# A change to a kernel

A Trainium2 kernel in raw Bass. Each change is traced through the code before it is run; then its result is given, and at the end why.

## The inputs

From the reference program:

~~~python
kernel_name = 'mk_adj_ffn_d1_adj_256_5d840a'
~~~

The reference program's inputs, by name, type and shape:

~~~text
x: float32 [4096, 256]
adj: int32 [4096, 4096]
L0_gnn_W: float32 [4, 256, 64]
L0_gnn_a: float32 [4, 128, 1]
L0_ffn_ln1_w: float32 [256]
L0_ffn_ln2_w: float32 [256]
L0_ffn_wq: float32 [256, 256]
L0_ffn_wk: float32 [128, 256]
L0_ffn_wv: float32 [128, 256]
L0_ffn_wo: float32 [256, 256]
L0_ffn_router_w: float32 [8, 256]
L0_ffn_w1: float32 [8, 682, 256]
L0_ffn_w2: float32 [8, 256, 682]
L0_ffn_w3: float32 [8, 682, 256]
~~~

## The kernel

This version passes the check below. Parts that the changes do not touch are left out, as marked.

~~~python
from contextlib import ExitStack
import numpy as np
import concourse.bass as bass
from concourse import mybir
P = 128
N = 4096
C = 256
KC = C // P
NT = N // P
CH = 512
NC = N // CH
TPC = CH // P
H = 4
D = C // H
DA = D + 1
PARTS = 3
GW = PARTS * DA
KV = 2
VW = 2 * (D + 1)
QKW = 6 * P
# ... lines 21 to 29 left out
RANK = slice(0, E)
EDGES = slice(E, E + NC)
UPTO = slice(E + NC, E + NC + E * E)
SLOT = slice(E + NC + E * E, E + NC + E * E + SLOTS)
ROW = slice(E + NC + E * E + SLOTS, E + NC + E * E + SLOTS + 1)
# ... lines 35 to 46 left out
    def sb(self, name, shape, dt=F32):
        return self.ctx.enter_context(self.nc.sbuf_tensor(name, shape, dt))
# ... lines 49 to 51 left out
    def sem(self, name):
        if not self.sems:
            self.ctx.callback(self.clear)
        self.sems.append(self.nc.alloc_semaphore(name=name))
        return self.sems[-1]
# ... lines 57 to 59 left out
class Chain:
    def __init__(self, eng, sem):
        self.eng, self.sem, self.base, self.n = eng, sem, 0, 0
    def at(self, base):
        self.base, self.n = base, 0
    def step(self, ins):
        self.n += 1
        ins.then_inc(self.sem, 1)
        self.eng.wait_ge(self.sem, self.base + self.n)
def spread(ap, axis, count):
    ap = ap.unsqueeze(axis)
    shape = list(ap.shape)
    shape[axis] = count
    return ap.to_broadcast(shape)
def inverse_root(chain, v, root, y, t, roots_out, n):
    chain.eng.wait_ge(roots_out, n)
    chain.step(chain.eng.reciprocal(y, root))
    chain.step(chain.eng.tensor_tensor(t, y, y, ALU.mult))
    chain.step(chain.eng.tensor_tensor(t, t, v, ALU.mult))
    chain.step(chain.eng.tensor_scalar(t, t, -0.5, 1.5, ALU.mult, ALU.add))
    chain.step(chain.eng.tensor_tensor(y, y, t, ALU.mult))
def graph_prepare(nc, io, keep):
    with ExitStack() as ctx:
        m = Pool(nc, ctx)
        x = m.sb("gp_x", [P, NT, C])
        w = m.sb("gp_w", [P, KC, C + 2 * H])
        w_t = m.sb("gp_wt", [D, H, C])
        a_t = m.sb("gp_a", [D, 2 * H])
        ident = m.sb("gp_ident", [P, P])
        mean_of = m.sb("gp_ones", [P, P])
        st = m.sb("gp_stats", [P, NT, 6])
        mu = m.sb("gp_mu", [P, NT])
        var = m.sb("gp_var", [P, NT])
        tmp = m.sb("gp_tmp", [P, NT])
        root = m.sb("gp_root", [P, NT])
        rstd = m.sb("gp_rstd", [P, NT])
        xn = m.sb("gp_xn", [P, 2, C])
        xt = m.sb("gp_xt", [P, 2, KC, P])
        wh = m.sb("gp_wh", [P, NT, H, DA])
        rows = m.sb("gp_rows", [H, N])
        cm = m.sb("gp_cmax", [P, H])
        ca = m.sb("gp_call", [P, H])
        s2, s1 = keep.s2, keep.s1
        e2 = m.sb("gp_e2", [P, NT, H])
        f2 = m.sb("gp_f2", [P, NT, H])
        d2 = m.sb("gp_d2", [P, NT, H])
# ... lines 106 to 117 stand in the diff
        set_up = m.sem("gp_set_up")
        stats_done = m.sem("gp_stats_done")
        var_done = m.sem("gp_var_done")
        root_done = m.sem("gp_root_done")
        xn_done = m.sem("gp_xn_done")
        xn_turned = m.sem("gp_xn_turned")
        xt_kept = m.sem("gp_xt_kept")
        wh_done = m.sem("gp_wh_done")
        rows_done = m.sem("gp_rows_done")
        wh_kept = m.sem("gp_wh_kept")
        rows_kept = m.sem("gp_rows_kept")
        scores_kept = m.sem("gp_scores_kept")
        summed = m.sem("gp_summed")
        mean_kept = m.sem("gp_mean_kept")
        max_done = m.sem("gp_max_done")
        all_max = m.sem("gp_all_max")
        exps_in = m.sem("gp_exps_in")
        exps_done = m.sem("gp_exps_done")
        val_done = m.sem("gp_val_done")
        hi_done = m.sem("gp_hi_done")
        rest_done = m.sem("gp_rest_done")
        mid_done = m.sem("gp_mid_done")
# ... lines 140 to 150 stand in the diff
            sp.dma_start(ident[:], io["ident"]).then_inc(loaded, 16)
            sp.dma_start(mean_of[:], io["mean_of"]).then_inc(loaded, 16)
            sp.wait_ge(rows_kept, NT)
            sp.dma_start(io["s1_rows"], rows[:]).then_inc(stored, 16)
            sp.wait_ge(stored, 16)
        @block.tensor
        def _(pe):
            pe.wait_ge(loaded, 16 * LOADS)
            for k in range(KC):
                for h in range(H):
                    for s in range(2):
                        col = k * 2 * H + (1 - s) * H + h
                        last = pe.matmul(ps_m[:, col:col + 1], w_t[:, h, k * P:(k + 1) * P],
# ... lines 164 to 176 stand in the diff
                    pe.wait_ge(scores_kept, i * 2 + b)
                    for k in range(KC):
                        last = pe.matmul(ps_w[b][:, 0:C + H * 2], xt[:, b, k, :], w[:, k, :], start=k == 0, stop=k == KC - 1)
                    last.then_inc(wh_done, 1)
                    pe.wait_ge(rows_kept, i * 2 + b)
# ... lines 182 to 187 stand in the diff
            last.then_inc(summed, 1)
        @block.scalar
# ... lines 190 to 200 stand in the diff
                    act.activation(s2[:, bass.ds(i * 2 + b, 1), :], ps_w[b][:, C:C + H].unsqueeze(1), ACT.Copy)
# ... lines 202 to 249 stand in the diff
            dve.tensor_reduce(cm[:], s2[:].rearrange("p t h -> p h t"), AX.X, ALU.max).then_inc(max_done, 1)
            dve.wait_ge(all_max, 1)
            dve.tensor_tensor(d2[:], s2[:], spread(ca[:], 1, NT), ALU.subtract).then_inc(exps_in, 1)
            chain.step(dve.tensor_tensor(u[:], s1[:], spread(ca[:], 1, NT), ALU.add))
# ... lines 254 to 278 stand in the diff
    chain.step(dve.tensor_scalar(mu[:], mu[:], 0.5, None, ALU.mult))
    chain.step(dve.tensor_tensor(tmp[:], st[:, :, 1], st[:, :, 4], ALU.subtract))
    chain.step(dve.tensor_tensor(tmp[:], tmp[:], tmp[:], ALU.mult))
    chain.step(dve.tensor_tensor(var[:], st[:, :, 2], st[:, :, 5], ALU.add))
    chain.step(dve.tensor_scalar(var[:], var[:], 1.0 / C, None, ALU.mult))
    chain.step(dve.scalar_tensor_tensor(var[:], tmp[:], 0.25, var[:], ALU.mult, ALU.add))
    if raw_var is not None:
        chain.step(dve.tensor_copy(raw_var[:], var[:]))
    dve.tensor_scalar(var[:], var[:], 1e-5, None, ALU.add).then_inc(var_done, 1)
def graph_attention(nc, io, keep):
    QJ = N // 4
    NP2 = NT // 2
    STEPS = H * NP2
    MASKS = 4
    AHEAD = TPC
    with ExitStack() as ctx:
        m = Pool(nc, ctx)
        nat = m.sb("ga_nat", [P, 4, TPC, QJ], BF16)
        no_edge = m.sb("ga_no_edge", [P, NT, CH], BF16)
        identb = m.sb("ga_identb", [P, P], BF16)
        s1b = m.sb("ga_s1b", [P, H, CH])
        sign = m.sb("ga_sign", [P, 2, 2, CH], BF16)
        pos = m.sb("ga_pos", [P, MASKS, 2, CH], BF16)
        neg = m.sb("ga_neg", [P, MASKS, 2, CH], BF16)
        out = m.sb("ga_out", [P, TPC, C])
        xr = m.sb("ga_xr", [P, TPC, C])
        te = m.sb("ga_te", [P, TPC, DA])
        tf = m.sb("ga_tf", [P, TPC, DA])
        lone = m.sb("ga_lone", [P, TPC, 1])
        den = m.sb("ga_den", [P, TPC, 1])
        acc = [m.bank(f"ga_acc{b}", F32, TPC) for b in range(2)]
        ps_t = [acc[1][:, b * 512:(b + 1) * 512].bitcast(BF16) for b in range(AHEAD)]
        cast_in = m.sem("ga_cast_in")
        adj_in = [m.sem(f"ga_adj_in{q}") for q in range(4)]
        rows_in = [m.sem(f"ga_rows_in{h}") for h in range(H)]
        x_in = m.sem("ga_x_in")
        turned = m.sem("ga_turned")
# ... lines 316 to 325 left out
        COUNTED = TAIL - 1
        TAIL_AT = NP2 - TAIL
        @block.gpsimd
        def _(pool):
            pool.dma_start(identb[:], io["ident"]).then_inc(cast_in, 16)
            for q in range(4):
                pool.dma_start(nat[:, q], io["adj"][0:CH, q * QJ:(q + 1) * QJ].rearrange("(t p) j -> p t j", p=P)).then_inc(adj_in[q], 16)
            with pool.Fori(1, NC) as c:
                for q in range(4):
                    pool.wait_ge(turned, c * NP2 + ((q + 1) * (NP2 // 4) - NP2))
                    src = io["adj"][bass.ds(c * CH, CH), q * QJ:(q + 1) * QJ].rearrange("(t p) j -> p t j", p=P)
                    pool.dma_start(nat[:, q], src).then_inc(adj_in[q], 16)
        @block.sync
        def _(sp):
            def load_rows(c, h):
                sp.dma_start(s1b[:, h, :], io["s1_rows"][h, bass.ds(c * CH, CH)].partition_broadcast(P)).then_inc(rows_in[h], 16)
            def load_x(c):
                sp.dma_start(xr[:], io["x"][bass.ds(c * CH, CH), :].rearrange("(t p) f -> p t f", p=P)).then_inc(x_in, 16)
            def store(c):
                sp.wait_ge(steps, c * (H * COUNTED) + H * COUNTED)
                sp.dma_start(io["x1"][bass.ds(c * CH, CH), :].rearrange("(t p) f -> p t f", p=P), out[:]).then_inc(stored, 16)
# ... lines 347 to 349 left out
            with sp.Fori(0, NC - 1) as c:
# ... lines 351 to 358 left out
        def _(pe):
            pe.wait_ge(cast_in, 16)
            with pe.Fori(0, NC) as c:
                def turn(n):
                    q, k, b = n // (NP2 // 4), n % (NP2 // 4), n % AHEAD
                    if k == 0:
                        pe.wait_ge(adj_in[q], c * 16 + 16)
                    if n >= AHEAD:
                        pe.wait_ge(no_edge_kept[n % 2], c * (NP2 // 2) + (n - AHEAD) // 2 + 1)
                    for j in range(2):
                        for it in range(TPC):
                            last = pe.transpose(ps_t[b][:, j * CH + it * P:j * CH + (it + 1) * P],
                                                nat[:, q, it, (2 * k + j) * P:(2 * k + j + 1) * P], identb[:])
                    last.then_inc(turned, 1)
                pe.wait_ge(sums_read, c * H)
                for n in range(AHEAD):
                    turn(n)
                for h in range(H):
# ... lines 377 to 381 left out
                    for n in range(NP2):
                        if h == 0 and n + AHEAD < NP2:
                            turn(n + AHEAD)
                        step = h * NP2 + n
                        for r, (mask, ready, g) in enumerate(((pos, pos_done, keep.ge), (neg, neg_done, keep.gf))):
# ... lines 387 to 395 left out
        def _(act):
            with act.Fori(0, NC) as c:
                def keep_edges(n):
# ... lines 399 to 401 left out
                    act.activation(no_edge[:, 2 * n:2 * n + 2, :], ps_t[n % AHEAD].rearrange("p (j i) -> p j i", j=2), ACT.Relu,
# ... lines 403 to 415 left out
        def _(dve):
            with dve.Fori(0, NC) as c:
                def keep_edges(n):
                    dve.wait_ge(turned, c * NP2 + (n + 1))
                    dve.tensor_scalar(no_edge[:, 2 * n:2 * n + 2, :], ps_t[n % AHEAD].rearrange("p (j i) -> p j i", j=2), 0.0, None,
                                      ALU.is_le).then_inc(no_edge_kept[1], 1)
                def tail(h, k):
# ... lines 423 to 425 left out
                    def by(f):
                        return spread(f[:, bass.ds(c * TPC, TPC), h], 2, DA)
                    cols = slice(h * D, (h + 1) * D)
                    done = h * COUNTED + (k if k < 2 else k - 1)
                    if done > 0:
                        dve.wait_ge(steps, c * (H * COUNTED) + done)
# ... lines 432 to 444 left out
                    elif k == 5:
                        ins = dve.tensor_scalar(lone[:], te[:, :, D:DA], 0.0, None, ALU.is_equal)
                    elif k == 6:
                        ins = dve.tensor_tensor(den[:], te[:, :, D:DA], lone[:], ALU.add)
# ... lines 449 to 452 left out
                    elif k == 9:
                        ins = dve.tensor_tensor(tf[:, :, 0:D], lone[:].to_broadcast([P, TPC, D]), spread(keep.mean[:, cols], 1, TPC), ALU.mult)
                    elif k == 10:
                        ins = dve.tensor_tensor(te[:, :, 0:D], te[:, :, 0:D], tf[:, :, 0:D], ALU.add)
                    elif k == 11:
                        if h == 0:
                            dve.wait_ge(x_in, c * 16 + 16)
# ... lines 460 to 496 left out
        last = pe.matmul(out, ll, rh, start=False, stop=stop and k == n - 1, skip_group_check=shared)
    return last
def project_qkv(nc, io, keep):
    with ExitStack() as ctx:
# ... lines 501 to 504 left out
        wh = m.sb("pq_wh", [P, KC, QKW + P], F32R)
        wl = m.sb("pq_wl", [P, KC, QKW + P], F32R)
        ln1 = m.sb("pq_ln1", [P, KC])
        ident = m.sb("pq_ident", [P, P])
        trig = [m.sb(f"pq_trig{b}", [P, 2, CH]) for b in range(2)]
        st = m.sb("pq_stats", [P, NT, 6])
        mu = m.sb("pq_mu", [P, NT])
# ... lines 512 to 514 left out
        rstd = m.sb("pq_rstd", [P, NT])
# ... lines 516 to 523 left out
        ps_t = [m.bank(f"pq_ps_t{k}") for k in range(KC)]
# ... lines 525 to 527 left out
        loaded = m.sem("pq_loaded")
        x1_in = [m.sem(f"pq_x1_in{q}") for q in range(4)]
        trig_in = [m.sem(f"pq_trig_in{b}") for b in range(2)]
        wh_done = m.sem("pq_wh_done")
        wl_done = m.sem("pq_wl_done")
        dve_steps = m.sem("pq_dve_steps")
        stats_done = m.sem("pq_stats_done")
# ... lines 535 to 556 left out
        LOADS = 3
        MOVES = 6
        def run(eng, chunk):
            with eng.Fori(0, NC // 2 - 1) as pair:
                for b in range(2):
                    chunk(pair * 2 + b, b, pair, False)
            for b in range(2):
                chunk(NC - 2 + b, b, NC // 2 - 1, b == 1)
        @block.sync
        def _(sp):
            def load_trig(c, b):
                sp.dma_start(trig[b][:], io["trig"][:, :, bass.ds(c * CH, CH)]).then_inc(trig_in[b], 16)
            def chunk(c, b, pair, last):
# ... lines 570 to 573 left out
                at = bass.ds(c * CH, CH)
# ... lines 575 to 582 left out
                tiles = bass.ds(c * TPC, TPC)
                for g in range(KV):
                    sp.dma_start(io["va"][g, :, tiles, :], va[:, tiles, g, :].bitcast(F32)).then_inc(stored, 16)
            for q in range(4):
                sp.dma_start(y[:, 8 * q:8 * q + 8, :], io["x1"].rearrange("(t p) f -> p t f", p=P)[:, 8 * q:8 * q + 8, :]).then_inc(x1_in[q], 16)
                if q == 0:
                    sp.dma_start(raw[:], io["w_qkv"].rearrange("(k p) o -> p k o", p=P)).then_inc(loaded, 16)
                    sp.dma_start(ln1[:], io["ln1"]).then_inc(loaded, 16)
                    sp.dma_start(ident[:], io["ident"]).then_inc(loaded, 16)
            load_trig(0, 0)
            sp.wait_ge(ones_set, 2)
            run(sp, chunk)
# ... lines 595 to 598 left out
        def _(pool):
            pool.memset(va[:, :, :, D:DA].bitcast(F32), 1.0).then_inc(ones_set, 1)
            pool.memset(va[:, :, :, DA + D:VW].bitcast(F32), 0.0).then_inc(ones_set, 1)
            pool.wait_ge(ones_set, 2)
        @block.scalar
        def _(act):
            def high_part(c, b):
                act.wait_ge(turned, c + 1)
                for k in range(KC):
                    act.activation(hh[b][:, k, :], ps_t[k][:], ACT.Copy, scale=ln1[:, k:k + 1]).then_inc(hh_done, 1)
            def chunk(c, b, pair, last):
                act.wait_ge(moved[b], pair * (16 * MOVES))
                for j in range(3):
# ... lines 612 to 615 left out
                    act.activation(rh[b][:, j, :], ta[:, j, :], ACT.Copy).then_inc(rh_done, 1)
                act.wait_ge(v_done, c + 1)
                act.activation(va[:, bass.ds(c * TPC, TPC), :, 0:D].rearrange("p t g d -> p (t g) d"),
                               ps_v[:].rearrange("p (t g d) -> p (t g) d", g=KV, d=D), ACT.Copy).then_inc(vh_done, 1)
            act.wait_ge(loaded, 16 * LOADS)
            act.activation(wh[:], raw[:], ACT.Copy).then_inc(wh_done, 1)
# ... lines 622 to 626 left out
            run(act, chunk)
        @block.tensor
        def _(pe):
            def turn(c):
                pe.wait_ge(hn_done, c * TPC + TPC)
                for k in range(KC):
                    for it in range(TPC):
                        last = pe.transpose(ps_t[k][:, it * P:(it + 1) * P], hn[:, it, k * P:(k + 1) * P], ident[:])
                last.then_inc(turned, 1)
            def chunk(c, b, pair, last_chunk):
# ... lines 637 to 639 left out
                for j in range(3):
                    if j == 2 and not last_chunk:
                        turn(c + 1)
                    pe.wait_ge(tb_done, c * 3 + max(0, j - 1))
                    pe.wait_ge(ta_done, c * 3 + max(0, j - 1))
                    for s, ps in ((0, ps_a), (1, ps_b)):
                        col = slice((2 * j + s) * P, (2 * j + s + 1) * P)
# ... lines 647 to 655 left out
            pe.wait_ge(loaded, 16 * LOADS)
            pe.wait_ge(wh_done, 1)
# ... lines 658 to 661 left out
        def _(dve):
            chain = Chain(dve, dve_steps)
            def normalise(c):
                for it in range(TPC):
                    t = c * TPC + it
                    dve.tensor_scalar(hn[:, it:it + 1, :], y[:, bass.ds(t, 1), :], rstd[:, bass.ds(t, 1)], None, ALU.mult).then_inc(hn_done, 1)
            def low_part(c, b):
                for k in range(KC):
                    dve.wait_ge(hh_done, c * KC + (k + 1))
                    dve.scalar_tensor_tensor(hl[b][:, k, :], ps_t[k][:], ln1[:, k:k + 1], hh[b][:, k, :].bitcast(F32), ALU.mult,
                                             ALU.subtract).then_inc(hl_done, 1)
            def chunk(c, b, pair, last):
# ... lines 674 to 676 left out
                dve.wait_ge(trig_in[b], pair * 16 + 16)
                dve.wait_ge(moved[b], pair * (16 * MOVES))
                for j in range(3):
# ... lines 680 to 690 left out
                    dve.tensor_tensor(rl[b][:, j, :], ta[:, j, :], rh[b][:, j, :].bitcast(F32), ALU.subtract).then_inc(rl_done, 1)
                dve.wait_ge(vh_done, c + 1)
                vt = va[:, bass.ds(c * TPC, TPC), :, :].rearrange("p t g d -> p (t g) d")
                dve.tensor_tensor(vt[:, :, DA:DA + D], ps_v[:].rearrange("p (t g d) -> p (t g) d", g=KV, d=D),
                                  vt[:, :, 0:D].bitcast(F32), ALU.subtract).then_inc(vl_done, 1)
            dve.wait_ge(loaded, 16 * LOADS)
            dve.wait_ge(wh_done, 1)
            dve.tensor_tensor(wl[:], raw[:], wh[:].bitcast(F32), ALU.subtract).then_inc(wl_done, 1)
            for t in range(NT):
                if t % 8 == 0:
                    dve.wait_ge(x1_in[t // 8], 16)
                dve.bn_stats(st[:, t, :], y[:, t, :]).then_inc(stats_done, 1)
            dve.wait_ge(stats_done, NT)
# ... lines 704 to 708 left out
            with dve.Fori(0, NT // 4) as i:
                for b in range(4):
                    t = i * 4 + b
                    dve.tensor_scalar(y[:, bass.ds(t, 1), :], y[:, bass.ds(t, 1), :], mu[:, bass.ds(t, 1)], rstd[:, bass.ds(t, 1)],
                                      ALU.subtract, ALU.mult).then_inc(y_done, 1)
# ... lines 714 to 718 left out
def sequence_attention(nc, io, keep):
    with ExitStack() as ctx:
        m = Pool(nc, ctx)
        identb = m.sb("sa_identb", [P, P], BF16)
        ident = m.sb("sa_ident", [P, P])
# ... lines 724 to 790 left out
        def _(sp):
            sp.dma_start(ident[:], io["ident"]).then_inc(const_in, 16)
            sp.wait_ge(zeros_set, 1)
            with sp.Fori(0, KV) as g:
                for n, (c, b) in enumerate(ROUNDS):
# ... lines 796 to 798 left out
                    if n in BLANKED_AT:
                        at = g * (SLOTS * CH // KV) + BLANKED_AT.index(n) * BLANK
                        sp.dma_start(io["sorted_rows"][bass.ds(at, BLANK), :].rearrange("(p r) f -> p (r f)", p=P), zeros[:]).then_inc(blanked, 16)
# ... lines 802 to 805 left out
        def _(pool):
            pool.memset(onesf[:], 1.0).then_inc(ones_set, 1)
            pool.memset(zeros[:], 0.0).then_inc(zeros_set, 1)
            for tile, name in ((identb, "ident"), (late_k, "late_k"), (late_q, "late_q")):
                pool.dma_start(tile[:], io[name]).then_inc(cast_in, 16)
            with pool.Fori(0, KV) as g:
                rows = bass.ds(g * D, D)
                pool.wait_ge(p_used, g * SECOND)
                def load_kv(tiles, done):
                    at = slice(tiles.start * P, tiles.stop * P)
                    pool.dma_start(ks[0:D, at], io["k_high"][rows, at]).then_inc(done, 16)
                    pool.dma_start(ks[D:P, at], io["k_low"][rows, at]).then_inc(done, 16)
                    pool.dma_start(kb[0:D, at], io["k_high"][rows, at]).then_inc(done, 16)
                    pool.dma_start(va[:, tiles], io["va"][bass.ds(g, 1), :, tiles, :].rearrange("g p t d -> (g p) t d")).then_inc(done, 16)
# ... lines 820 to 910 left out
        def _(act):
            act.wait_ge(ones_set, 1)
            act.activation(ones[:], onesf[:, 0:DA], ACT.Copy).then_inc(ones_set, 1)
# ... lines 914 to 917 left out
            with act.Fori(0, KV) as g:
                def keep_shift(n):
                    act.wait_ge(spread_done, g * R + (n + 1))
                    act.wait_ge(p_used, g * SECOND + (second_before[n - 2] if n >= 3 else 0))
                    act.activation(qb[n % 3][D:DA, :], ps_m[D:DA, :], ACT.Copy).then_inc(shift_done, 1)
                def keep_sums(n):
                    act.wait_ge(p_used, g * SECOND + second_before[n + 1])
                    act.wait_ge(y_turned, g * R + n)
                    act.activation(ysb[:], ps_y[0:DA, :], ACT.Copy).then_inc(y_kept, 1)
# ... lines 927 to 930 left out
                def high_part(n, i):
# ... lines 932 to 934 left out
                    act.activation(ph[step % 3][:, lo:CH], ps_s[step % 3][:, lo:CH], ACT.Copy).then_inc(ph_done, 1)
# ... lines 936 to 946 left out
        def _(dve):
            dve.wait_ge(const_in, 16)
            with dve.Fori(0, KV) as g:
# ... lines 950 to 955 left out
                def shift(n):
# ... lines 957 to 962 left out
                    for it in range(TPC):
                        dve.tensor_scalar(dg[:, it, :], ident[:], m4[n % 2][:, it:it + 1], -1.0, ALU.mult, ALU.mult).then_inc(diag_done, 1)
                def finish(n):
                    dve.wait_ge(y_turned, g * R + (n + 1))
                    px = ps_x[:, 0:TPC * DA].rearrange("p (t d) -> p t d", d=DA)
                    dve.reciprocal(rec[:].unsqueeze(2), px[:, :, D:DA]).then_inc(rec_done, 1)
                    dve.wait_ge(rec_done, g * R + (n + 1))
                    dve.wait_ge(stored[n % 2], g * (8 * R) + 16 * (n // 2))
                    dve.tensor_tensor(yo[n % 2][:], px[:, :, 0:D], spread(rec[:], 2, D), ALU.mult).then_inc(y_done, 1)
                maxima(0, range(len(first[0])))
                shift(0)
                for n in range(R):
                    for i, (kt, lo) in enumerate(second[n]):
                        step = second_before[n] + i
                        dve.wait_ge(ph_done, g * SECOND + (step + 1))
                        dve.tensor_tensor(pl[step % 3][:, lo:CH], ps_s[step % 3][:, lo:CH], ph[step % 3][:, lo:CH].bitcast(F32),
                                          ALU.subtract).then_inc(pl_done, 1)
# ... lines 980 to 986 left out
def join_and_route(nc, io, keep):
    with ExitStack() as ctx:
        m = Pool(nc, ctx)
        y = keep.y
        ident = m.sb("jr_ident", [P, P])
# ... lines 992 to 999 left out
        before = m.sb("jr_before", [P, P], BF16)
# ... lines 1001 to 1030 left out
        ps_t = [[m.bank(f"jr_ps_t{b}{k}") for k in range(KC)] for b in range(2)]
# ... lines 1032 to 1034 left out
        loaded = m.sem("jr_loaded")
# ... lines 1036 to 1066 left out
        exps_done = m.sem("jr_exps_done")
# ... lines 1068 to 1070 left out
        LOADS = 5
        @block.sync
        def _(sp):
            sp.dma_start(wo[:], io["w_o"].rearrange("(k p) o -> p k o", p=P)).then_inc(loaded, 16)
            sp.dma_start(ident[:], io["ident"]).then_inc(loaded, 16)
            sp.dma_start(wr[:], io["w_r"].rearrange("(k p) o -> p k o", p=P)).then_inc(loaded, 16)
            sp.dma_start(ln2[:], io["ln2"]).then_inc(loaded, 16)
            sp.dma_start(plan[:], io["plan"]).then_inc(loaded, 16)
            with sp.Fori(0, NC // 2) as i:
                for b in range(2):
                    sp.wait_ge(ya_turned, i * 2 + b)
                    sp.dma_start(ya[b][:], io["ya"][bass.ds((i * 2 + b) * CH, CH), :].rearrange("(t p) f -> p t f", p=P)).then_inc(ya_in[b], 16)
# ... lines 1083 to 1089 left out
        def _(pool):
            pool.dma_start(before[:], io["before"]).then_inc(cast_in, 16)
            pool.memset(ones[:], 1.0).then_inc(ones_set, 1)
            for c in range(NC):
                tiles = slice(c * TPC, (c + 1) * TPC)
                pool.wait_ge(x1_in[c % 2], 16 * (c // 2 + 1))
                pool.wait_ge(hn_turned, c + 1)
                pool.tensor_tensor(y[:, tiles, :], y[:, tiles, :], ya[c % 2][:], ALU.add).then_inc(x1_added, 1)
# ... lines 1098 to 1110 left out
        def _(pe):
            pe.wait_ge(loaded, 16 * LOADS)
# ... lines 1113 to 1170 left out
        def _(act):
            act.wait_ge(loaded, 16 * LOADS)
            act.activation(woh[:], wo[:], ACT.Copy).then_inc(high_done, 1)
            act.activation(wrh[:], wr[:], ACT.Copy).then_inc(high_done, 1)
# ... lines 1175 to 1190 left out
            for c in range(NC):
# ... lines 1192 to 1201 left out
                act.activation(lt[:, b, :], ps_l[0:E, :], ACT.Copy).then_inc(lt_kept, 1)
            act.wait_ge(shifted, 1)
            act.activation(lg[:], lg[:], ACT.Exp).then_inc(exps_done, 1)
            act.wait_ge(expert_in[0], 16)
            act.activation(keep.wh[0][:], keep.raw[0][:], ACT.Copy).then_inc(expert_high, 1)
        @block.vector
        def _(dve):
            chain = Chain(dve, steps)
            dve.wait_ge(high_done, 2)
            dve.tensor_tensor(wol[:], wo[:], woh[:].bitcast(F32), ALU.subtract).then_inc(low_done, 1)
            dve.tensor_tensor(wrl[:], wr[:], wrh[:].bitcast(F32), ALU.subtract).then_inc(low_done, 1)
# ... lines 1213 to 1225 left out
            def normalise(c):
                tiles = slice(c * TPC, (c + 1) * TPC)
                dve.tensor_tensor(hn[:, tiles, :], y[:, tiles, :], spread(r2[:, tiles], 2, C), ALU.mult).then_inc(hn_done, 1)
# ... lines 1229 to 1246 left out
            dve.tensor_tensor(lg[:], lg[:], spread(one[:], 2, E), ALU.subtract).then_inc(shifted, 1)
            dve.wait_ge(exps_done, 1)
# ... lines 1249 to 1298 left out
            dve.tensor_tensor(keep.wl[0][:], keep.raw[0][:], keep.wh[0][:].bitcast(F32), ALU.subtract).then_inc(expert_low, 1)
# ... lines 1300 to 1302 left out
def experts(nc, io, keep):
    PIECE = EW // PIECES
    TURN_AT = MT - 3
    with ExitStack() as ctx:
        m = Pool(nc, ctx)
        ident = m.sb("ex_ident", [P, P])
# ... lines 1309 to 1321 left out
        loaded = m.sem("ex_loaded")
# ... lines 1323 to 1343 left out
        def run(eng, slot):
            with eng.Fori(0, SLOTS // 2) as pair:
                for b in range(2):
                    slot(pair * 2 + b, b, pair, False)
            slot(SLOTS - 1, 0, SLOTS // 2, True)
        @block.sync
        def _(sp):
            def load(s, b):
                sp.dma_start(rows[b][:], io["sorted_rows"][bass.ds(s * CH, CH), :].rearrange("(t p) f -> p t f", p=P)).then_inc(rows_in[b], 16)
            def slot(s, b, pair, last):
# ... lines 1354 to 1358 left out
                sp.dma_start(io["expert_rows"][bass.ds(s * CH, CH), :].rearrange("(t p) f -> p t f", p=P), out[b][:]).then_inc(stored[b], 16)
            sp.dma_start(ident[:], io["ident"]).then_inc(loaded, 16)
            sp.dma_start(ln2[:], io["ln2"]).then_inc(loaded, 16)
# ... lines 1362 to 1373 left out
        def _(pe):
            def turn(s, b, pair, k):
                if k == 0:
                    pe.wait_ge(rows_in[b], pair * 16 + 16)
                for it in range(TPC):
                    last = pe.transpose(ps_x[k][:, it * P:(it + 1) * P], rows[b][:, it, k * P:(k + 1) * P], ident[:])
                last.then_inc(turned, 1)
# ... lines 1381 to 1415 left out
            pe.wait_ge(loaded, 32)
# ... lines 1417 to 1422 left out
        def _(act):
            def hidden(base, mt):
# ... lines 1425 to 1430 left out
                act.activation(ph[mt % 3][0:tall(mt), :], prod[mt % 2][0:tall(mt), :], ACT.Copy).then_inc(ph_done, 1)
            def split_rows(s, b, k):
                act.wait_ge(turned, s * KC + (k + 1))
                act.activation(xh[b][:, k, :], ps_x[k][:], ACT.Copy, scale=ln2[:, k:k + 1]).then_inc(xh_done, 1)
            def slot(s, b, pair, last):
                for mt in range(MT):
                    if mt > 0:
                        hidden(s * MT, mt)
                    if mt < PIECES and not last:
                        if mt == 0:
                            act.wait_ge(used, s * MT)
                            act.wait_ge(expert_in[1 - b], pair * 16 + 16 * b)
                        at = slice(mt * PIECE, (mt + 1) * PIECE)
                        act.activation(keep.wh[1 - b][:, at], keep.raw[1 - b][:, at], ACT.Copy).then_inc(high_split, 1)
# ... lines 1445 to 1450 left out
                act.wait_ge(stored[b], pair * 16)
                act.activation(out[b][:, 0:2, :], ps_o[0][:].rearrange("p (t f) -> p t f", t=2), ACT.Copy).then_inc(out_act, 1)
            act.wait_ge(loaded, 32)
# ... lines 1454 to 1458 left out
        def _(dve):
            def hidden(base, mt):
# ... lines 1461 to 1468 left out
                dve.tensor_tensor(pl[mt % 3][0:n, :], prod[mt % 2][0:n, :], ph[mt % 3][0:n, :].bitcast(F32),
                                  ALU.subtract).then_inc(pl_done, 1)
            def split_rows(s, b, k):
                dve.wait_ge(xh_done, s * KC + (k + 1))
                dve.scalar_tensor_tensor(xl[b][:, k, :], ps_x[k][:], ln2[:, k:k + 1], xh[b][:, k, :].bitcast(F32),
                                         ALU.mult, ALU.subtract).then_inc(xl_done, 1)
            def slot(s, b, pair, last):
                for mt in range(MT):
                    if mt > 0:
                        hidden(s * MT, mt)
                    if mt < PIECES and not last:
                        at = slice(mt * PIECE, (mt + 1) * PIECE)
                        dve.wait_ge(high_split, s * PIECES + (mt + 1))
                        dve.tensor_tensor(keep.wl[1 - b][:, at], keep.raw[1 - b][:, at], keep.wh[1 - b][:, at].bitcast(F32),
                                          ALU.subtract).then_inc(low_split, 1)
# ... lines 1484 to 1489 left out
                dve.wait_ge(stored[b], pair * 16)
# ... lines 1491 to 1495 left out
def combine(nc, io, keep):
    RING = 4
    with ExitStack() as ctx:
# ... lines 1499 to 1507 left out
        def _(pool):
            for t in range(NT):
                if t >= RING:
                    pool.wait_ge(added, t - RING + 1)
                for r in range(2):
                    pool.indirect_dma_start(got[t % RING][r][:], None, io["expert_rows"],
                                            bass.IndirectOffsetOnAxis(keep.place[:, r, t:t + 1], 0)).then_inc(row_in[t % RING][r], 16)
        @block.vector
        def _(dve):
            for t in range(NT):
                for r, done in enumerate((half, added)):
# ... lines 1519 to 1521 left out
                    dve.scalar_tensor_tensor(y[:, t, :], got[t % RING][r][:], keep.share[:, r, t:t + 1], y[:, t, :],
                                             ALU.mult, ALU.add).then_inc(done, 1)
# ... lines 1524 to 1537 left out
def build(nc, io, stages=(1, 3, 5)):
    scratch(nc, io)
    if 1 in stages:
        keep = Keep()
# ... lines 1542 to 1548 left out
            keep.ge = g.sb("ge", [P, NT * H, GW], BF16)
            keep.gf = g.sb("gf", [P, NT * H, GW], BF16)
            graph_prepare(nc, io, keep)
            graph_attention(nc, io, keep)
    keep = Keep()
    with ExitStack() as ctx:
        g = Pool(nc, ctx)
        keep.y = g.sb("y", [P, NT, C])
# ... lines 1557 to 1644 left out
    io = {name: nc.dram_tensor(name, a.shape, mybir.dt.from_np(a.dtype), kind="ExternalInput").ap() for name, a in arrays.items()}
# ... lines 1646 to 1648 left out
~~~

## The check

Each version is built for the chip and then run in the instruction-level simulator with its race detector on. The run must end, and the outputs must be finite and agree with the reference within bounds. A version can fail by a data race, a semaphore race, a deadlock, NaN or inf, wrong values, a read of memory that it has not written, or a refusal by the build. The simulator fills memory that was never written with NaN and refuses most reads of bytes that still belong to an earlier tile.

## Change 1, to the kernel above

~~~diff
--- before.py
+++ after.py
@@ -106,12 +106,13 @@
         u = m.sb("gp_u", [P, NT, H])
         u2 = m.sb("gp_u2", [P, NT, H])
         um = m.sb("gp_um", [P, NT, H])
-        val = m.sb("gp_val", [P, 2, TPC * H, DA])
+        val = x[:].rearrange("p t f -> p (t f)")[:, 0:4 * TPC * H * DA].rearrange("p (n e a d) -> p n e a d", n=2, e=2, d=DA)
         ps_t = [m.bank(f"gp_ps_t{b}") for b in range(2)]
         ps_w = [m.bank(f"gp_ps_w{b}") for b in range(2)]
         ps_r = [m.bank(f"gp_ps_r{b}") for b in range(2)]
         ps_m = m.bank("gp_ps_m")
         loaded = m.sem("gp_loaded")
+        x_in = [m.sem(f"gp_x_in{q}") for q in range(4)]
         wa_done = m.sem("gp_wa_done")
         wa_kept = m.sem("gp_wa_kept")
         dve_steps = m.sem("gp_dve_steps")
@@ -140,11 +141,15 @@
         lo_done = m.sem("gp_lo_done")
         stored = m.sem("gp_stored")
         block = ctx.enter_context(nc.Block())
-        LOADS = 9
+        LOADS = 5
+        def run(eng, pair):
+            with eng.Fori(0, NT // 2 - 1) as i:
+                pair(i, False)
+            pair(NT // 2 - 1, True)
         @block.sync
         def _(sp):
             for q in range(4):
-                sp.dma_start(x[:, 8 * q:8 * q + 8, :], io["x"].rearrange("(t p) f -> p t f", p=P)[:, 8 * q:8 * q + 8, :]).then_inc(loaded, 16)
+                sp.dma_start(x[:, 8 * q:8 * q + 8, :], io["x"].rearrange("(t p) f -> p t f", p=P)[:, 8 * q:8 * q + 8, :]).then_inc(x_in[q], 16)
             sp.dma_start(w[:, :, 0:C], io["w_cat"].rearrange("(k p) o -> p k o", p=P)).then_inc(loaded, 16)
             sp.dma_start(w_t[:], io["w_t"].rearrange("h o f -> o h f")).then_inc(loaded, 16)
             sp.dma_start(a_t[:], io["a_t"]).then_inc(loaded, 16)
@@ -164,13 +169,17 @@
                                          a_t[:, 2 * h + s:2 * h + s + 1], start=True, stop=True)
             last.then_inc(wa_done, 1)
             pe.wait_ge(wa_kept, 1)
-            with pe.Fori(0, NT // 2) as i:
-                for b in range(2):
-                    pe.wait_ge(xn_done, i * 2 + (b + 1))
-                    pe.wait_ge(xt_kept, i * 2 + b)
-                    for k in range(KC):
-                        last = pe.transpose(ps_t[b][:, k * P:(k + 1) * P], xn[:, b, k * P:(k + 1) * P], ident[:])
-                    last.then_inc(xn_turned, 1)
+            def turn(b, done, kept):
+                pe.wait_ge(xn_done, done)
+                if kept is not None:
+                    pe.wait_ge(xt_kept, kept)
+                for k in range(KC):
+                    last = pe.transpose(ps_t[b][:, k * P:(k + 1) * P], xn[:, b, k * P:(k + 1) * P], ident[:])
+                last.then_inc(xn_turned, 1)
+            def pair(i, last_pair):
+                if not last_pair:
+                    for b in range(2):
+                        turn(b, i * 2 + (b + 3), i * 2 + (b + 1))
                 for b in range(2):
                     pe.wait_ge(xt_kept, i * 2 + (b + 1))
                     pe.wait_ge(wh_kept, i * 2 + b)
@@ -182,6 +191,9 @@
                     for k in range(KC):
                         last = pe.matmul(ps_r[b][0:H, 0:P], w[:, k, C + H:C + 2 * H], xt[:, b, k, :], start=k == 0, stop=k == KC - 1)
                     last.then_inc(rows_done, 1)
+            for b in range(2):
+                turn(b, b + 1, None)
+            run(pe, pair)
             pe.wait_ge(wh_kept, NT)
             for t in range(NT):
                 last = pe.matmul(ps_m[:, 0:C], mean_of[:], wh[:, t, :, 0:D], start=t == 0, stop=t == NT - 1)
@@ -190,11 +202,14 @@
         def _(act):
             act.wait_ge(var_done, 1)
             act.activation(root[:], var[:], ACT.Sqrt).then_inc(root_done, 1)
-            with act.Fori(0, NT // 2) as i:
-                for b in range(2):
-                    act.wait_ge(xn_turned, i * 2 + (b + 1))
-                    act.wait_ge(rows_done, i * 2 + b)
-                    act.activation(xt[:, b, :, :], ps_t[b][:, 0:C].rearrange("p (k n) -> p k n", k=KC), ACT.Copy).then_inc(xt_kept, 1)
+            def keep_turned(b):
+                act.activation(xt[:, b, :, :], ps_t[b][:, 0:C].rearrange("p (k n) -> p k n", k=KC), ACT.Copy).then_inc(xt_kept, 1)
+            def pair(i, last):
+                if not last:
+                    for b in range(2):
+                        act.wait_ge(xn_turned, i * 2 + (b + 3))
+                        act.wait_ge(rows_done, i * 2 + (b + 1))
+                        keep_turned(b)
                 for b in range(2):
                     act.wait_ge(wh_done, i * 2 + (b + 1))
                     act.wait_ge(wh_kept, i * 2 + (b + 1))
@@ -202,48 +217,69 @@
                     act.activation(s1[:, bass.ds(i * 2 + b, 1), :], ps_w[b][:, C + H:C + 2 * H].unsqueeze(1), ACT.Copy).then_inc(scores_kept, 1)
                     act.wait_ge(rows_done, i * 2 + (b + 1))
                     act.activation(rows[:, bass.ds((i * 2 + b) * P, P)], ps_r[b][0:H, 0:P], ACT.Copy).then_inc(rows_kept, 1)
+            for b in range(2):
+                act.wait_ge(xn_turned, b + 1)
+                keep_turned(b)
+            run(act, pair)
             act.wait_ge(exps_in, 1)
             act.activation(e2[:], d2[:], ACT.Exp).then_inc(exps_done, 1)
             act.activation(f2[:], d2[:], ACT.Exp, scale=SLOPE).then_inc(exps_done, 1)
             act.wait_ge(exps_in, 3)
             act.activation(keep.e1[:], u[:], ACT.Exp).then_inc(exps_done, 1)
             act.activation(keep.f1[:], u2[:], ACT.Exp).then_inc(exps_done, 1)
-            with act.Fori(0, NC) as i:
-                for b, g in enumerate((keep.ge, keep.gf)):
-                    gv = g[:, bass.ds(i * TPC * H, TPC * H), :]
-                    act.wait_ge(val_done, i * 2 + (b + 1))
-                    act.activation(gv[:, :, 0:DA], val[:, b], ACT.Copy).then_inc(hi_done, 1)
-                    act.wait_ge(rest_done, i * 2 + (b + 1))
-                    act.activation(gv[:, :, DA:2 * DA], val[:, b], ACT.Copy).then_inc(mid_done, 1)
+            for n in range(NC):
+                for e, g in enumerate((keep.ge, keep.gf)):
+                    gv = g[:, n * TPC * H:(n + 1) * TPC * H, :]
+                    act.wait_ge(val_done, n * 2 + (e + 1))
+                    act.activation(gv[:, :, 0:DA], val[:, n % 2, e], ACT.Copy).then_inc(hi_done, 1)
+                for e, g in enumerate((keep.ge, keep.gf)):
+                    gv = g[:, n * TPC * H:(n + 1) * TPC * H, :]
+                    act.wait_ge(rest_done, n * 2 + (e + 1))
+                    act.activation(gv[:, :, DA:2 * DA], val[:, n % 2, e], ACT.Copy).then_inc(mid_done, 1)
         @block.gpsimd
         def _(pool):
             pool.memset(wh[:, :, :, D:DA], 1.0).then_inc(set_up, 1)
             pool.wait_ge(max_done, 1)
             pool.partition_all_reduce(ca[:], cm[:], P, bass.bass_isa.ReduceOp.max).then_inc(all_max, 1)
+            pool.wait_ge(set_up, 1)
+            pool.wait_ge(wh_kept, NT)
+            pool.wait_ge(exps_done, 2)
+            for n in range(NC):
+                tiles = slice(n * TPC, (n + 1) * TPC)
+                for e, f in enumerate((e2, f2)):
+                    if n >= 2:
+                        pool.wait_ge(lo_done, 2 * (n - 2) + (e + 1))
+                    pool.tensor_tensor(val[:, n % 2, e], wh[:, tiles, :, :].rearrange("p t h d -> p (t h) d"),
+                                       spread(f[:, tiles, :].rearrange("p t h -> p (t h)"), 2, DA), ALU.mult).then_inc(val_done, 1)
         @block.vector
         def _(dve):
             chain = Chain(dve, dve_steps)
+            for n in range(NT):
+                if n % 8 == 0:
+                    dve.wait_ge(x_in[n // 8], 16)
+                dve.bn_stats(st[:, n, :], x[:, n, :]).then_inc(stats_done, 1)
             dve.wait_ge(loaded, 16 * LOADS)
             dve.wait_ge(wa_done, 1)
             dve.tensor_copy(w[:, :, C:C + 2 * H], ps_m[:, 0:KC * 2 * H].rearrange("p (k c) -> p k c", k=KC)).then_inc(wa_kept, 1)
-            with dve.Fori(0, NT // 4) as i:
-                for b in range(4):
-                    dve.bn_stats(st[:, bass.ds(i * 4 + b, 1), :].rearrange("p t s -> p (t s)"),
-                                 x[:, bass.ds(i * 4 + b, 1), :].rearrange("p t s -> p (t s)")).then_inc(stats_done, 1)
             dve.wait_ge(stats_done, NT)
             layer_norm_tail(chain, st, mu, var, tmp, var_done)
             inverse_root(chain, var[:], root[:], rstd[:], tmp[:], root_done, 1)
-            with dve.Fori(0, NT // 2) as i:
+            def normalise(tile, b):
+                dve.tensor_scalar(xn[:, b:b + 1, :], x[:, bass.ds(tile, 1), :], mu[:, bass.ds(tile, 1)], rstd[:, bass.ds(tile, 1)],
+                                  ALU.subtract, ALU.mult).then_inc(xn_done, 1)
+            def pair(i, last):
+                if not last:
+                    for b in range(2):
+                        dve.wait_ge(xn_turned, i * 2 + (b + 1))
+                        normalise(i * 2 + (b + 2), b)
                 for b in range(2):
-                    t = i * 2 + b
-                    dve.wait_ge(xn_turned, t)
-                    dve.tensor_scalar(xn[:, b:b + 1, :], x[:, bass.ds(t, 1), :], mu[:, bass.ds(t, 1)], rstd[:, bass.ds(t, 1)],
-                                      ALU.subtract, ALU.mult).then_inc(xn_done, 1)
-                for b in range(2):
-                    t = i * 2 + b
-                    dve.wait_ge(wh_done, t + 1)
-                    dve.tensor_copy(wh[:, bass.ds(t, 1), :, 0:D].rearrange("p t h d -> p (t h) d"),
+                    tile = i * 2 + b
+                    dve.wait_ge(wh_done, tile + 1)
+                    dve.tensor_copy(wh[:, bass.ds(tile, 1), :, 0:D].rearrange("p t h d -> p (t h) d"),
                                     ps_w[b][:, 0:C].rearrange("p (h d) -> p h d", h=H)).then_inc(wh_kept, 1)
+            for b in range(2):
+                normalise(b, b)
+            run(dve, pair)
             dve.wait_ge(summed, 1)
             dve.tensor_copy(keep.mean[:], ps_m[:, 0:C]).then_inc(mean_kept, 1)
             dve.wait_ge(scores_kept, NT)
@@ -254,25 +290,15 @@
             chain.step(dve.scalar_tensor_tensor(um[:], u[:], SLOPE, u[:], ALU.mult, ALU.max))
             chain.step(dve.scalar_tensor_tensor(u2[:], u[:], SLOPE, um[:], ALU.mult, ALU.subtract))
             dve.tensor_tensor(u[:], u[:], um[:], ALU.subtract).then_inc(exps_in, 2)
-            dve.wait_ge(exps_done, 2)
-            dve.wait_ge(set_up, 1)
-            with dve.Fori(0, NC) as i:
-                whv = wh[:, bass.ds(i * TPC, TPC), :, :].rearrange("p t h d -> p (t h) d")
-                for b, s in enumerate((e2, f2)):
-                    dve.wait_ge(lo_done, i * 2)
-                    dve.tensor_tensor(val[:, b], whv,
-                                      spread(s[:, bass.ds(i * TPC, TPC), :].rearrange("p t h -> p (t h)"), 2, DA),
-                                      ALU.mult).then_inc(val_done, 1)
-                for b, g in enumerate((keep.ge, keep.gf)):
-                    gv = g[:, bass.ds(i * TPC * H, TPC * H), :]
-                    dve.wait_ge(val_done, i * 2 + 2)
-                    dve.wait_ge(hi_done, i * 2 + (b + 1))
-                    dve.tensor_tensor(val[:, b], val[:, b], gv[:, :, 0:DA], ALU.subtract).then_inc(rest_done, 1)
-                for b, g in enumerate((keep.ge, keep.gf)):
-                    gv = g[:, bass.ds(i * TPC * H, TPC * H), :]
-                    dve.wait_ge(rest_done, i * 2 + 2)
-                    dve.wait_ge(mid_done, i * 2 + (b + 1))
-                    dve.tensor_tensor(gv[:, :, 2 * DA:3 * DA], val[:, b], gv[:, :, DA:2 * DA], ALU.subtract).then_inc(lo_done, 1)
+            for n in range(NC):
+                for e, g in enumerate((keep.ge, keep.gf)):
+                    gv = g[:, n * TPC * H:(n + 1) * TPC * H, :]
+                    dve.wait_ge(hi_done, n * 2 + (e + 1))
+                    dve.tensor_tensor(val[:, n % 2, e], val[:, n % 2, e], gv[:, :, 0:DA], ALU.subtract).then_inc(rest_done, 1)
+                for e, g in enumerate((keep.ge, keep.gf)):
+                    gv = g[:, n * TPC * H:(n + 1) * TPC * H, :]
+                    dve.wait_ge(mid_done, n * 2 + (e + 1))
+                    dve.tensor_tensor(gv[:, :, 2 * DA:3 * DA], val[:, n % 2, e], gv[:, :, DA:2 * DA], ALU.subtract).then_inc(lo_done, 1)
 def layer_norm_tail(chain, st, mu, var, tmp, var_done, raw_var=None):
     dve = chain.eng
     chain.step(dve.tensor_tensor(mu[:], st[:, :, 1], st[:, :, 4], ALU.add))
~~~

### Trace

1. Hunks in order.
 - Allocations: `val` stops being a tile and becomes a view over the start of `x`, split by n and e. Four semaphores `x_in` are added.
 - `LOADS` goes from 9 to 5. `run` is added: `Fori(0, 15)` over pairs, then pair 15. The `x` loads increment `x_in[q]`.
 - PE: `turn` becomes a function, with tiles 0 and 1 turned before the loop and pair i turning tiles 2i+2 and 2i+3 before its matmuls. This touches `ps_t`, `xn`, `xn_turned` and `xt_kept`.
 - ACT: `keep_turned` for tiles 0 and 1 comes first, and pair i keeps the next pair's tiles before its own scores and rows. This touches `xt`, `rows_done`, `scores_kept` and `rows_kept`. The high and middle part loops are unrolled.
 - Pool: the `val` products move here, with waits on `set_up`, `wh_kept`, `exps_done` and `lo_done`.
 - DVE: `bn_stats` goes first behind `x_in`, `normalise` runs a pair ahead, and the remainder loops are unrolled without the product.

2. View size. 4 * 4 * 4 * 65 = 4160 elements against 32 * 256 = 8192 in `x`, and a = 4160 / (2 * 2 * 65) = 16 = TPC * H. Each `val[:, n % 2, e]` is [P, 16, 65], which matches `wh` rearranged and `spread(..., 2, DA)`. Shapes and bounds hold.

3. Loads. Nine loads included four of `x`, leaving 5, as `LOADS` says. DVE waits `x_in[n // 8]` at n = 0, 8, 16, 24 before each `bn_stats` group, one semaphore per load. The later reads of `x` in `normalise` sit behind all four waits on the same queue.

4. Start of the pipeline, by hand. DVE normalises tiles 0 and 1 (`xn_done` 2). PE turns tile 0 after `xn_done` 1 and tile 1 after 2, giving `xn_turned` 2. ACT waits `xn_turned` 1 and 2 and keeps both, giving `xt_kept` 2. No earlier user of `ps_t` or `xt` exists here, so `kept is None` leaves nothing unordered.

5. Pair 0 on DVE: wait `xn_turned` 1, normalise tile 2; wait `xn_turned` 2, normalise tile 3; `xn_done` is 4. Then it waits `wh_done` 1. The slot `xn[:, 0]` is free because tile 0 has been transposed. No stall so far.

6. Pair 0 on PE, first part: `turn(0, 3, 1)` and `turn(1, 4, 2)`. `xn_done` reaches 4 and `xt_kept` is 2, so both run and `xn_turned` reaches 4. `ps_t[b]` is overwritten only after ACT has read it.

7. Pair 0 on PE, second part, b = 0: `pe.wait_ge(xt_kept, 1)`, `wh_kept` 0, then the printed `pe.wait_ge(scores_kept, i * 2 + b)` = 0. The `ps_w` matmuls give `wh_done` 1, the `rows_kept` 0 wait passes, and `rows_done` becomes 1. DVE copies `wh` tile 0, so `wh_kept` is 1.
 For b = 1: `xt_kept` 2 holds, `wh_kept` 1 holds, and `scores_kept` must be at least 1. Who supplies it?

8. The only printed increment of `scores_kept` is on the ACT copy into `s1`, in the second loop of ACT's `pair`. Before it, pair 0 on ACT runs:
 `act.wait_ge(xn_turned, i * 2 + (b + 3))`
 `act.wait_ge(rows_done, i * 2 + (b + 1))`
 for b = 0 and b = 1. With b = 0 it needs `xn_turned` 3 and `rows_done` 1, both reached, and it keeps tile 2 (`xt_kept` 3). With b = 1 it needs `xn_turned` 4, reached, and `rows_done` 2.

9. `rows_done` 2 comes from PE's rows matmul for tile 1. That instruction stands behind `pe.wait_ge(scores_kept, 1)` and also behind `pe.wait_ge(rows_kept, 1)`. Both counts are raised only in ACT's second loop, which stands behind the `rows_done` 2 wait. PE waits for ACT and ACT waits for PE.

10. Could either queue step past its wait? The Trainium skill's PSUM page calls the ScalarE queue strict FIFO, and its TensorE page keeps matmuls in program order, with only weight loads pulled ahead. The ACT scores copy cannot overtake its own queue's wait, nor can the tile 1 matmul. Could another engine raise `scores_kept`? No other queue does, and ACT's copy into `s1` increments it exactly once per tile, so no spare increment exists. The old code avoided this: ACT kept tile 1 on `rows_done` >= 1, which PE reaches with no score kept. Moving the keeps one pair ahead shifted the needed count to 2, past a PE step that depends on ACT. The cycle is closed.

11. State at the stop: `rows_done` 1, `wh_done` 1, `wh_kept` 1, `scores_kept` 0, `rows_kept` 0. DVE sits at `wh_done` 2, Pool at `max_done` 1, and SP at `rows_kept` 32. None of them can raise `scores_kept` or `rows_done`.

12. Remaining places, briefly. Would Pool's first write of `val` over `x` race with `normalise`? Pool waits `wh_kept` NT, and tile 31's `wh_kept` follows `wh_done` 32, its `xt_kept`, `xn_turned` and `xn_done`, so every read of `x` is over.
 The ones column of `wh` is covered by `pool.wait_ge(set_up, 1)`, which also meets the skill's warning about consecutive Pool instructions. `e2` and `f2` are covered by `exps_done` 2, which ACT reaches in order.

13. Ring of `val`: n = 2, e = 0 waits `lo_done` 1, the last read of slot 0, e = 0. n = 7, e = 1 waits `lo_done` 12, which is n = 5, e = 1. The middle trip n = 4, e = 1 waits 6, which is n = 2, e = 1. In-place subtraction waits `hi_done`, so ACT's read is over; DVE's own reread passes through `rest_done`, ACT and `mid_done`. Pool operands are all in SBUF, so the PSUM page's bar on GpSimd does not touch them. These lines are sound but would never be reached.

14. Weighing. The aliasing and the move to Pool close cleanly. The pipelined pair does not: in pair 0 ACT waits for `rows_done` 2 before keeping tile 3, while PE's tile 1 waits for `scores_kept` 1, which ACT gives only afterwards. This holds on every schedule and comes before any output is written. The forecast is a deadlock in the first trip of the `graph_prepare` loop.

Verdict before the run: it deadlocks (chance of passing: 2 in 100).

### Result

The version deadlocked.

~~~text
DeadlockException: Deadlock detected!
simulate(): machine quiescent with 25 timeline(s) still parked — deadlock:
  Core 0: PE waits for ACT, ACT waits for PE.
  The program has branches, so an instruction said to be still to come may never run.
  Core 0: PE is stuck at I-124 (Matmult, kernel.py:188): gp_scores_kept (Sem119) is 0 and must be >= 1. ACT I-220 (Activation, kernel.py:217) would add 1, but comes 5 instructions after I-208, where ACT is stuck; 3 more instructions would add to it.
  Core 0: ACT is stuck at I-208 (Activation, kernel.py:206): gp_rows_done (Sem116) is 1 and must be >= 2. PE I-120 (Matmult, kernel.py:192) adds 1 on each pass of its loop, and PE is stuck i
~~~

## Trying a fix

Steps 8 and 9 found this: PE's `gp_scores_kept` 0 (needs 1) and ACT's `gp_rows_done` 1 (needs 2), in a message cut in its ACT line, close the cycle. ACT must finish each tile's scores and rows before keeping that slot's next tile.

~~~diff
--- before.py
+++ after.py
@@ -206,9 +206,4 @@
                 act.activation(xt[:, b, :, :], ps_t[b][:, 0:C].rearrange("p (k n) -> p k n", k=KC), ACT.Copy).then_inc(xt_kept, 1)
             def pair(i, last):
-                if not last:
-                    for b in range(2):
-                        act.wait_ge(xn_turned, i * 2 + (b + 3))
-                        act.wait_ge(rows_done, i * 2 + (b + 1))
-                        keep_turned(b)
                 for b in range(2):
                     act.wait_ge(wh_done, i * 2 + (b + 1))
@@ -218,4 +213,7 @@
                     act.wait_ge(rows_done, i * 2 + (b + 1))
                     act.activation(rows[:, bass.ds((i * 2 + b) * P, P)], ps_r[b][0:H, 0:P], ACT.Copy).then_inc(rows_kept, 1)
+                    if not last:
+                        act.wait_ge(xn_turned, i * 2 + (b + 3))
+                        keep_turned(b)
             for b in range(2):
                 act.wait_ge(xn_turned, b + 1)
~~~

ACT now keeps tile 0's scores and rows on `rows_done` 1, so PE can issue tile 1. The rows wait also protects `xt[:, b]`, and PE turns the next pair before its matmuls, so `xn_turned` 3 and 4 need nothing later from ACT. `xt_kept` reaches 4 before pair 1. Pair 15 keeps nothing, giving 32 in all. The remaining risk is the aliased `val` on Pool, never reached before; its counts close on paper. Chance of passing: 90 in 100.

The patched version passed the check.

The run confirms that the cycle is gone and every output passes; no chip run was made. The patch cures the fault and keeps the change, giving up ACT's keep of both next tiles before the pair's scores. "ACT must finish each tile's scores and rows" is too strong: one bank per `b` lets PE's waits ask for less. The forecast puts the scores "on `rows_done` 1"; they wait for `wh_done` and `wh_kept` 1.

## Why change 1 failed

A wait can be met only if some queue reaches the counted increment without first passing that wait; the rule comes from the code and the message. Before the change, ACT's keeps for pair i asked only for `rows_done` up to 2i + 1, which PE reached with the scores of earlier pairs.

A chip would likely hang too (not run): the skill's hang page names unsatisfiable semaphore waits as a cause.

The trace in hindsight. The forecast of a deadlock was right, and steps 8 and 9 decided it; both hold. Step 9's second edge, `rows_kept` 1, is real though the message prints only the first. Step 11's state agrees with the two values that the message prints; its DVE, Pool and SP positions follow from the code but are not in the quoted message. Step 10's account of the old code recounts: tile 1 was kept on `rows_done` 1. The patched version keeps the view over `x` and the Pool products, so its result agrees with steps 12 and 13, in the simulator only. No deciding line was left out.

To carry over. When a stage is moved earlier or later in a loop that several engines share, write out the first, a middle and the last trip, and check that each count waited for is reached without anything that stands, directly or through other engines' waits, behind that same wait; where that fails, compare each wait with what the buffer reuse really needs.
